# A change to a kernel

A Trainium2 kernel in Tile for eight cores. Each change is traced through the code before it is run; then its result is given, and at the end why.

## The inputs

From the reference program:

~~~python
kernel_name = 'mk_conv_seq_d2_conv_nchw512_r4_beae93'
~~~

The reference program's inputs, by name, type and shape, before any split over the cores:

~~~text
x: bfloat16 [16, 128, 32, 32]
L0_conv_norm_w: bfloat16 [128]
L0_conv_norm_b: bfloat16 [128]
L0_conv_qkv_w: bfloat16 [384, 128]
L0_conv_qkv_b: bfloat16 [384]
L0_conv_proj_w: bfloat16 [128, 128]
L0_conv_proj_b: bfloat16 [128]
L1_conv_norm1_w: bfloat16 [1, 128, 1, 1]
L1_conv_conv_w: bfloat16 [128, 128]
L1_conv_conv_b: bfloat16 [128]
L1_conv_norm2_w: bfloat16 [1, 128, 1, 1]
L1_conv_ffn_w1: bfloat16 [512, 128]
L1_conv_ffn_b1: bfloat16 [512]
L1_conv_ffn_w2: bfloat16 [128, 512]
L1_conv_ffn_b2: bfloat16 [128]
~~~

## The kernel

This version passes the check below.

~~~python
import concourse.bass as bass
import concourse.tile as tile
from concourse import mybir
from concourse.libnrt import (
    PhysicalAddress,
    get_dma_mask_from_physical,
    logical_to_physical_core_id,
)
F32 = mybir.dt.float32
BF16 = mybir.dt.bfloat16
I32 = mybir.dt.int32
ACTF = mybir.ActivationFunctionType
ALU = mybir.AluOpType
ET = mybir.EngineType
C = 128
L = 1024
NIMG = 2
BLOCKS = [(0, 0, 512), (0, 512, 512), (1, 0, 512), (1, 512, 256), (1, 768, 256)]
NB = len(BLOCKS)
LAG = 2
UG = 3
TAIL = [3, 2, 0, 4, 2, 3, 4, 2, 4, 3, 4, 2, 3, 1, 4, 0, 3, 4, 4, 2, 3, 1, 4, 2, 3, 4, 4, 3, 4]
SAFE = 82944.0
def input_shard_spec():
    return {"x": (("core_a", "core_b", "hbm"), None, None, None)}
def kernel(tc, ins, outs):
    nc = tc.nc
    ins = {k: v[tuple(slice(None) for _ in v.shape)] for k, v in ins.items()}
    out = outs[0][:, :, :, :]
    out_v = out.rearrange("(r i) c h w -> i c r (h w)", i=NIMG)
    x_v = ins["x"].rearrange("i c h w -> i c (h w)")
    from contextlib import ExitStack
    with ExitStack() as es:
        cst = es.enter_context(tc.tile_pool(name="cst", bufs=1))
        stg = es.enter_context(tc.tile_pool(name="stg", bufs=1))
        ppool = es.enter_context(tc.tile_pool(name="pp", bufs=6))
        wk = es.enter_context(tc.tile_pool(name="wk", bufs=2))
        wl = es.enter_context(tc.tile_pool(name="wl", bufs=1))
        fb = es.enter_context(tc.tile_pool(name="fb", bufs=2))
        ps_s = es.enter_context(
            tc.tile_pool(name="ps_s", bufs=2, space=bass.MemoryType.PSUM)
        )
        ps_m = es.enter_context(
            tc.tile_pool(name="ps_m", bufs=2, space=bass.MemoryType.PSUM)
        )
        def misc(shape=(C, 512), dt=F32):
            return ps_m.tile(list(shape), dt, name="misc", tag="m")
        def stile():
            return ps_s.tile([C, UG * 512], F32, name="sps", tag="s")
        recv = [stg.tile([C, 8, w], BF16, name=f"recv{b}") for b, (_, _, w) in enumerate(BLOCKS)]
        ysb = [stg.tile([C, w], BF16, name=f"ysb{b}") for b, (_, _, w) in enumerate(BLOCKS)]
        cc = es.enter_context(
            tc.collective(
                replica_groups=[list(range(8))],
                shared_outs=[r[:] for r in recv],
                sems=NB,
            )
        )
        ms = tc.manual_schedule(engines={ET.PE, ET.Activation, ET.DVE, ET.Pool})
        es.enter_context(ms)
        xs = [cst.tile([C, L], BF16, name=f"x{i}") for i in range(NIMG)]
        nc.sync.dma_start(out=xs[0][:, 0:512], in_=x_v[0, :, 0:512])
        nc.scalar.dma_start(out=xs[0][:, 512:1024], in_=x_v[0, :, 512:1024])
        qw_nat = cst.tile([C, 3, C], BF16, name="qw_nat")
        nc.sync.dma_start(
            out=qw_nat[:], in_=ins["L0_conv_qkv_w"].rearrange("(t p) c -> p t c", p=C)
        )
        NV = 7
        vecs = cst.tile([NV, C], BF16, name="vecs")
        vec_srcs = [
            ins["L0_conv_norm_w"],
            ins["L0_conv_norm_b"],
            ins["L0_conv_proj_b"],
            ins["L1_conv_conv_b"],
            ins["L1_conv_ffn_b2"],
            ins["L1_conv_norm1_w"].rearrange("a c h w -> (a c h w)"),
            ins["L1_conv_norm2_w"].rearrange("a c h w -> (a c h w)"),
        ]
        qb_row = cst.tile([1, 3 * C], BF16, name="qb_row")
        b1_row = cst.tile([1, 4 * C], BF16, name="b1_row")
        nc.scalar.dma_start(out=vecs[0:1, :], in_=vec_srcs[0][None, :])
        nc.sync.dma_start(out=vecs[1:2, :], in_=vec_srcs[1][None, :])
        nc.scalar.dma_start(out=qb_row[:], in_=ins["L0_conv_qkv_b"][None, :])
        nc.scalar.preload_act_table_set("exp_and_others")
        nc.sync.dma_start(out=xs[1][:], in_=x_v[1])
        for i in range(2, 7):
            nc.sync.dma_start(out=vecs[i : i + 1, :], in_=vec_srcs[i][None, :])
        nc.sync.dma_start(out=b1_row[:], in_=ins["L1_conv_ffn_b1"][None, :])
        pw_nat = cst.tile([C, C], BF16, name="pw_nat")
        nc.sync.dma_start(out=pw_nat[:], in_=ins["L0_conv_proj_w"])
        cw_nat = cst.tile([C, C], BF16, name="cw_nat")
        nc.sync.dma_start(out=cw_nat[:], in_=ins["L1_conv_conv_w"])
        w1_nat = cst.tile([C, 4, C], BF16, name="w1_nat")
        nc.sync.dma_start(
            out=w1_nat[:], in_=ins["L1_conv_ffn_w1"].rearrange("(t p) c -> p t c", p=C)
        )
        w2_nat = cst.tile([C, 4 * C], BF16, name="w2_nat")
        nc.sync.dma_start(out=w2_nat[:], in_=ins["L1_conv_ffn_w2"])
        ident = cst.tile([C, C], BF16, name="ident")
        identf = cst.tile([C, C], F32, name="identf")
        nc.gpsimd.memset(identf[:], 0.0)
        nc.gpsimd.affine_select(
            out=identf[:], in_=identf[:], compare_op=ALU.not_equal, fill=1.0, base=0,
            pattern=[[-1, C]], channel_multiplier=1,
        )
        neg_half = cst.tile([C, 8], F32, name="neg_half")
        nc.gpsimd.memset(neg_half[:], -0.5)
        vT = [cst.tile([C, 8, 8, 32], BF16, name=f"vT{i}") for i in range(NIMG)]
        pw_pad = cst.tile([C, 8, 32], BF16, name="pw_pad")
        mneg = cst.tile([C, 8, 8, 32], BF16, name="mneg")
        nc.gpsimd.memset(vT[0][:, :, :, 16:32], 1.0)
        nc.gpsimd.memset(pw_pad[:], 0.0)
        ones_b = cst.tile([C, C], BF16, name="ones_b")
        nc.vector.memset(ones_b[:], 1.0)
        ones_r = cst.tile([1, 512], BF16, name="ones_r")
        nc.vector.memset(ones_r[:], 1.0)
        mean_col = cst.tile([C, 1], BF16, name="mean_col")
        nc.vector.memset(mean_col[:], 1.0 / C)
        wqT = cst.tile([C, 8, 32], BF16, name="wqT")
        wkT = cst.tile([C, 8, 32], BF16, name="wkT")
        wvT = cst.tile([C, 8, 16], BF16, name="wvT")
        nc.vector.memset(wqT[:], 0.0)
        nc.vector.memset(wkT[:], 0.0)
        brow = cst.tile([1, 3, 8, 32], BF16, name="brow")
        nc.vector.memset(brow[:], 0.0)
        nc.vector.memset(brow[:, 1, :, 16:17], 1.0)
        nc.vector.tensor_copy(ident[:], identf[:])
        gsum = cst.tile([C, 32], F32, name="gsum")
        nc.vector.tensor_reduce(
            out=gsum[:], in_=identf[:].rearrange("p (g k) -> p g k", k=4),
            axis=mybir.AxisListType.X, op=ALU.add,
        )
        gmat = cst.tile([C, 32, 4], F32, name="gmat")
        nc.vector.tensor_scalar(
            out=gmat[:], in0=gsum[:, :, None].to_broadcast([C, 32, 4]),
            scalar1=0.25, scalar2=None, op0=ALU.mult,
        )
        hid = [cst.tile([C, L], BF16, name=f"hid{i}") for i in range(NIMG)]
        qT = [[cst.tile([C, L], BF16, name=f"q{i}{g}") for g in range(2)] for i in range(NIMG)]
        kT = [[cst.tile([C, L], BF16, name=f"k{i}{g}") for g in range(2)] for i in range(NIMG)]
        vcol = cst.tile([C, NV], F32, name="vcol")
        bcol = cst.tile([C, 6], F32, name="bcol")
        bvb = cst.tile([C, 2], BF16, name="bvb")
        pbias = cst.tile([C, 1], F32, name="pbias")
        pwT = cst.tile([C, 2, C], BF16, name="pwT")
        cwT = cst.tile([C, C], BF16, name="cwT")
        w1T = cst.tile([C, 4 * C], BF16, name="w1T")
        w2T = cst.tile([C, 4, C], BF16, name="w2T")
        dsel = cst.tile([C, 4], F32, name="dsel")
        hsel = cst.tile([C, 4], BF16, name="hsel")
        hselh = cst.tile([C, 4], F32, name="hselh")
        NW, NBB, PB, CB, B2, N1W, N2W = range(7)
        gnt = {}
        def gn_stats(i, h):
            if h == 0:
                gnt[i] = cst.tile([C, 2, 6], F32, name=f"bnst{i}")
            nc.vector.bn_stats(
                out=gnt[i][:, h, :], in_=xs[i][:, 512 * h : 512 * h + 512]
            )
        def gn_mm(i):
            st = gnt[i]
            mv = wk.tile([C, 2], F32, name="mv", tag="mv")
            nc.vector.bn_aggr(out=mv[:], in_=st[:].rearrange("p a b -> p (a b)"))
            st2 = wk.tile([C, 2], F32, name="st2", tag="st2")
            nc.vector.tensor_copy(st2[:, 0:1], mv[:, 0:1])
            nc.vector.scalar_tensor_tensor(
                out=st2[:, 1:2], in0=mv[:, 0:1], scalar=mv[:, 0:1], in1=mv[:, 1:2],
                op0=ALU.mult, op1=ALU.add,
            )
            gps = misc((C, 2))
            nc.tensor.matmul(
                gps[:], lhsT=gmat[:].rearrange("p g k -> p (g k)"), rhs=st2[:],
                start=True, stop=True,
            )
            gm = wk.tile([C, 4], F32, name="gm", tag="gm")
            nc.vector.tensor_copy(gm[:, 0:2], gps[:])
            nc.vector.scalar_tensor_tensor(
                out=gm[:, 2:3], in0=gm[:, 0:1], scalar=gm[:, 0:1], in1=gm[:, 1:2],
                op0=ALU.mult, op1=ALU.subtract,
            )
            nc.vector.tensor_scalar(
                out=gm[:, 2:3], in0=gm[:, 2:3], scalar1=-1.0, scalar2=1e-5,
                op0=ALU.mult, op1=ALU.add,
            )
            rs = wk.tile([C, 3], F32, name="rs", tag="rs")
            nc.gpsimd.tensor_tensor(
                out=rs[:, 0:1], in0=gm[:, 2:3], in1=neg_half[:, 0:1], op=ALU.pow
            )
            gnt[i] = (gm, rs)
        def gn_scale(i):
            gm, rs = gnt[i]
            nc.vector.tensor_tensor(
                out=rs[:, 1:2], in0=rs[:, 0:1], in1=vcol[:, NW : NW + 1], op=ALU.mult
            )
            nc.vector.scalar_tensor_tensor(
                out=rs[:, 2:3], in0=gm[:, 0:1], scalar=rs[:, 1:2],
                in1=vcol[:, NBB : NBB + 1], op0=ALU.mult, op1=ALU.subtract,
            )
            for h in range(2):
                nc.vector.tensor_scalar(
                    out=hid[i][:, 512 * h : 512 * h + 512],
                    in0=xs[i][:, 512 * h : 512 * h + 512],
                    scalar1=rs[:, 1:2], scalar2=rs[:, 2:3],
                    op0=ALU.mult, op1=ALU.subtract,
                )
        def qk_mm(dst_ps, i, s, g, c0, n):
            w = (wqT, wkT)[s]
            nc.tensor.matmul(
                dst_ps,
                lhsT=w[:, 4 * g : 4 * g + 4, :].rearrange("c h k -> c (h k)"),
                rhs=hid[i][:, c0 : c0 + n],
                start=True, stop=True,
            )
        def qk_evac(src_ps, i, s, g, c0, n, act=False):
            dst = (qT, kT)[s][i][g][:, c0 : c0 + n]
            bias = bcol[:, 2 * s + g : 2 * s + g + 1]
            if act:
                nc.scalar.activation(out=dst, in_=src_ps, func=ACTF.Identity, bias=bias)
            else:
                nc.vector.tensor_scalar(
                    out=dst, in0=src_ps, scalar1=bias, scalar2=None, op0=ALU.add,
                )
        gn_stats(0, 0)
        gn_stats(0, 1)
        gn_mm(0)
        tp = misc((C, 3, C), BF16)
        for t in range(3):
            nc.tensor.transpose(tp[:, t, :], qw_nat[:, t, :], ident[:])
        tpv = tp[:].rearrange("c t (a) -> c (t a)").rearrange("c (h k) -> c h k", k=48)
        sa = stile()
        vps = sa[:, 0:16].bitcast(BF16)
        nc.tensor.transpose(vps[:, 0:2], vecs[0:2, :], ident[0:2, 0:2])
        nc.vector.tensor_copy(vcol[:, 0:2], vps[:, 0:2])
        qbv = qb_row[:].rearrange("p (h k) -> p h k", k=48)
        for s in range(3):
            nc.vector.tensor_copy(brow[:, s, :, 0:16], qbv[:, :, 16 * s : 16 * s + 16])
        nc.vector.tensor_copy(wqT[:, :, 0:16], tpv[:, :, 0:16])
        nc.vector.tensor_copy(wkT[:, :, 0:16], tpv[:, :, 16:32])
        for s in range(3):
            for g in range(2):
                nc.tensor.matmul(
                    sa[:, 512 + 2 * s + g : 512 + 2 * s + g + 1],
                    lhsT=brow[:, s, 4 * g : 4 * g + 4, :].rearrange("p h k -> p (h k)"),
                    rhs=ones_b[0:1, 0:1],
                    start=True, stop=True,
                )
        gn_scale(0)
        nc.vector.tensor_copy(bcol[:], sa[:, 512:518])
        sb = stile()
        qk_mm(sb[:, 0:512], 0, 0, 0, 0, 512)
        qk_mm(sb[:, 512:1024], 0, 1, 0, 0, 512)
        qk_evac(sb[:, 0:256], 0, 0, 0, 0, 256, act=True)
        qk_evac(sb[:, 256:512], 0, 0, 0, 256, 256)
        qk_evac(sb[:, 512:768], 0, 1, 0, 0, 256, act=True)
        qk_evac(sb[:, 768:1024], 0, 1, 0, 256, 256)
        nc.vector.tensor_copy(wvT[:], tpv[:, :, 32:48])
        def f_qk(i, s, g, h):
            ps = misc()
            qk_mm(ps[:], i, s, g, 512 * h, 512)
            qk_evac(ps[:], i, s, g, 512 * h, 512)
        def f_v(i, half):
            ps = misc()
            for t in range(4):
                nc.tensor.matmul(
                    ps[:, 128 * t : 128 * t + 128],
                    lhsT=hid[i][:, 128 * (4 * half + t) : 128 * (4 * half + t) + 128],
                    rhs=wvT[:].rearrange("c h k -> c (h k)"),
                    start=True, stop=True,
                )
            nc.vector.tensor_copy(
                vT[i][:, 4 * half : 4 * half + 4, :, 0:16],
                ps[:].rearrange("p (s h k) -> p s h k", s=4, h=8),
            )
        flag = [cst.tile([1, 1], I32, name=f"flag{i}") for i in range(NIMG)]
        sqt = {}
        def f_square(i, s, g):
            src = (qT, kT)[s][i][g]
            t = wk.tile([C, L], BF16, name="sq", tag=f"sq{s}{g}", bufs=1)
            nc.vector.tensor_tensor(out=t[:], in0=src[:], in1=src[:], op=ALU.mult)
            sqt[(i, s, g)] = t
        def f_norms(i):
            ps = misc((C, 2, 2, 8, 4))
            for s in range(2):
                for g in range(2):
                    for t in range(8):
                        nc.tensor.matmul(
                            ps[:, s, g, t, :],
                            lhsT=sqt[(i, s, g)][:, 128 * t : 128 * t + 128],
                            rhs=hsel[:], start=True, stop=True,
                        )
            mx = wk.tile([C, 2], F32, name="nmx", tag="nmx")
            nc.vector.tensor_reduce(
                out=mx[:], in_=ps[:].rearrange("p s g t k -> p s (g t k)"),
                axis=mybir.AxisListType.X, op=ALU.max,
            )
            return mx
        def f_flag(i, mx):
            ps = misc((1, 2, C))
            for s in range(2):
                nc.tensor.matmul(
                    ps[:, s, :], lhsT=mx[:, s : s + 1], rhs=identf[:],
                    start=True, stop=True,
                )
            m2 = wk.tile([1, 4], F32, name="m2", tag="m2")
            nc.vector.tensor_reduce(
                out=m2[:, 0:2], in_=ps[:], axis=mybir.AxisListType.X, op=ALU.max,
            )
            nc.vector.tensor_tensor(
                out=m2[:, 2:3], in0=m2[:, 0:1], in1=m2[:, 1:2], op=ALU.mult
            )
            nc.vector.tensor_scalar(
                out=flag[i][:], in0=m2[:, 2:3], scalar1=SAFE, scalar2=None, op0=ALU.is_le,
            )
        def gen_pro0():
            f_v(0, 0)
            yield 1
            f_qk(0, 1, 0, 1)
            yield 1
            f_v(0, 1)
            yield 1
            f_qk(0, 0, 1, 0)
            yield 1
            f_qk(0, 1, 1, 0)
            nc.vector.tensor_reduce(
                out=hselh[:], in_=identf[:].rearrange("p (j k) -> p j k", k=32),
                axis=mybir.AxisListType.X, op=ALU.add,
            )
            nc.vector.tensor_copy(
                dsel[:], identf[:].rearrange("p (j k) -> p j k", k=32)[:, :, 16]
            )
            yield 1
            f_qk(0, 1, 1, 1)
            f_square(0, 1, 0)
            yield 1
            f_qk(0, 0, 0, 1)
            f_square(0, 1, 1)
            yield 1
            f_qk(0, 0, 1, 1)
            f_square(0, 0, 0)
            f_square(0, 0, 1)
            nc.vector.tensor_copy(hsel[:], hselh[:])
            yield 2
            mx = f_norms(0)
            yield 1
            f_flag(0, mx)
            yield 1
        def gen_w():
            vp = misc((C, 16), BF16)
            nc.tensor.transpose(vp[:, 0:NV], vecs[0:NV, :], ident[0:NV, 0:NV])
            nc.vector.tensor_copy(vcol[:, 2:NV], vp[:, 2:NV])
            nc.vector.tensor_copy(
                pw_pad[:, :, 0:16], pw_nat[:].rearrange("o (h k) -> o h k", k=16)
            )
            yield 1
            pp = misc((C, 2, C), BF16)
            for g in range(2):
                nc.tensor.transpose(
                    pp[:, g, :],
                    pw_pad[:, 4 * g : 4 * g + 4, :].rearrange("o h k -> o (h k)"),
                    ident[:],
                )
            nc.vector.tensor_copy(pwT[:], pp[:])
            nc.vector.tensor_copy(bvb[:], bcol[:, 4:6])
            yield 2
            pb = misc((C, 1))
            for g in range(2):
                nc.tensor.matmul(
                    pb[:], lhsT=pwT[:, g, :], rhs=bvb[:, g : g + 1],
                    start=(g == 0), stop=(g == 1),
                )
            nc.vector.tensor_tensor(
                out=pbias[:], in0=pb[:], in1=vcol[:, PB : PB + 1], op=ALU.add
            )
            yield 1
            cp = misc((C, C), BF16)
            nc.tensor.transpose(cp[:], cw_nat[:], ident[:])
            nc.vector.tensor_copy(cwT[:], cp[:])
            yield 1
            wp = misc((C, 4, C), BF16)
            for t in range(4):
                nc.tensor.transpose(wp[:, t, :], w1_nat[:, t, :], ident[:])
            nc.vector.tensor_scalar(
                out=w1T[:], in0=wp[:].rearrange("c t h -> c (t h)"),
                scalar1=vcol[:, N2W : N2W + 1], scalar2=None, op0=ALU.mult,
            )
            yield 1
            wp2 = misc((C, 4, C), BF16)
            for t in range(4):
                nc.tensor.transpose(wp2[:, t, :], w2_nat[:, C * t : C * t + C], ident[:])
            nc.vector.tensor_copy(w2T[:], wp2[:])
            yield 1
        def gen_img1():
            nc.gpsimd.memset(vT[1][:, :, :, 16:32], 1.0)
            nc.gpsimd.memset(mneg[:], 0.0)
            gn_stats(1, 0)
            gn_stats(1, 1)
            yield 1
            gn_mm(1)
            yield 2
            gn_scale(1)
            yield 2
            for g in range(2):
                for s in range(2):
                    for h in range(2):
                        f_qk(1, s, g, h)
                        yield 1
                    f_square(1, s, g)
                f_v(1, g)
                yield 1
            yield 1
            mx = f_norms(1)
            yield 2
            f_flag(1, mx)
            yield 1
        def put_max(i):
            mxs = fb.tile([C, 8, 8], F32, name="mxs", tag="mxs", bufs=1)
            for g in range(2):
                for j in range(4):
                    rows = slice(32 * j, 32 * j + 32)
                    for tt in range(8):
                        sp = stile()
                        for h in range(2):
                            nc.tensor.matmul(
                                sp[:, 512 * h : 512 * h + 512],
                                lhsT=qT[i][g][rows, 128 * tt : 128 * tt + 128],
                                rhs=kT[i][g][rows, 512 * h : 512 * h + 512],
                                start=True, stop=True,
                            )
                        hd = 4 * g + j
                        nc.vector.tensor_reduce(
                            out=mxs[:, tt, hd : hd + 1], in_=sp[:, 0:1024],
                            axis=mybir.AxisListType.X, op=ALU.max,
                        )
            nc.vector.tensor_scalar(
                out=mneg[:, :, :, 16], in0=mxs[:], scalar1=-1.0, scalar2=None,
                op0=ALU.mult,
            )
            for g in range(2):
                sp = stile()
                for tt in range(8):
                    nc.tensor.matmul(
                        sp[:, 128 * tt : 128 * tt + 128],
                        lhsT=mneg[:, tt, 4 * g : 4 * g + 4, :].rearrange("p h k -> p (h k)"),
                        rhs=ident[:], start=True, stop=True,
                    )
                nc.vector.tensor_tensor(
                    out=qT[i][g][:], in0=sp[:, 0:1024], in1=qT[i][g][:], op=ALU.add
                )
        an_t = {}
        def gen_norm(b, g, pv):
            w = BLOCKS[b][2]
            nt = w // C
            pvs = wk.tile([C, 512], F32, name="pvs", tag="pvs")
            nc.vector.tensor_copy(pvs[:, 0:w], pv[:, 0:w])
            yield 1
            dps = misc((C, 4, 4))
            for t in range(nt):
                nc.tensor.matmul(
                    dps[:, t, :], lhsT=pvs[:, C * t : C * t + C], rhs=dsel[:],
                    start=True, stop=True,
                )
            rt = wk.tile([C, 4, 4], F32, name="rt", tag="rt")
            nc.vector.reciprocal(rt[:, 0:nt], dps[:, 0:nt])
            rx = wk.tile([C, 4, 4, 32], F32, name="rx", tag="rx")
            nc.gpsimd.tensor_copy(
                rx[:, 0:nt], rt[:, 0:nt, :, None].to_broadcast([C, nt, 4, 32])
            )
            yield 2
            rb = misc()
            for t in range(nt):
                nc.tensor.matmul(
                    rb[:, C * t : C * t + C],
                    lhsT=rx[:, t].rearrange("p j k -> p (j k)"),
                    rhs=identf[:], start=True, stop=True,
                )
            an = wk.tile([C, 512], BF16, name=f"an{g}", tag=f"an{g}")
            nc.vector.tensor_tensor(
                out=an[:, 0:w], in0=pvs[:, 0:w], in1=rb[:, 0:w], op=ALU.mult
            )
            an_t[(b, g)] = an
            yield 2
        def rms(b, src, nm, wcol=None):
            w = BLOCKS[b][2]
            nt = w // C
            sq = wk.tile([C, 512], BF16, name="rsq", tag="rsq")
            nc.vector.tensor_tensor(out=sq[:, 0:w], in0=src[:], in1=src[:], op=ALU.mult)
            yield 2
            mp = misc((C, 4))
            for t in range(nt):
                nc.tensor.matmul(
                    mp[:, t : t + 1], lhsT=sq[:, C * t : C * t + C], rhs=mean_col[:],
                    start=True, stop=True,
                )
            me = wk.tile([C, 4], F32, name="me", tag="me")
            nc.vector.tensor_scalar(
                out=me[:, 0:nt], in0=mp[:, 0:nt], scalar1=1e-8, scalar2=None, op0=ALU.add
            )
            rr = wk.tile([C, 4], BF16, name="rr", tag="rr")
            nc.gpsimd.tensor_tensor(
                out=rr[:, 0:nt], in0=me[:, 0:nt], in1=neg_half[:, 0:nt], op=ALU.pow
            )
            yield 3
            rb = misc()
            for t in range(nt):
                nc.tensor.matmul(
                    rb[:, C * t : C * t + C],
                    lhsT=rr[:, t : t + 1].to_broadcast([C, C]),
                    rhs=ident[:], start=True, stop=True,
                )
            xn = wl.tile([C, w], BF16, name=f"xn{nm}{b}")
            if wcol is None:
                nc.vector.tensor_tensor(out=xn[:], in0=src[:], in1=rb[:, 0:w], op=ALU.mult)
            else:
                nc.vector.scalar_tensor_tensor(
                    out=xn[:], in0=src[:], scalar=wcol, in1=rb[:, 0:w],
                    op0=ALU.mult, op1=ALU.mult,
                )
            rms_out[(b, nm)] = xn
        rms_out = {}
        def gen_l1(b):
            i, t0, w = BLOCKS[b]
            pp = misc()
            for g in range(2):
                nc.tensor.matmul(
                    pp[:, 0:w], lhsT=pwT[:, g, :], rhs=an_t[(b, g)][:, 0:w],
                    start=(g == 0), stop=(g == 1),
                )
            x1 = wl.tile([C, w], F32, name=f"x1{b}")
            nc.vector.scalar_tensor_tensor(
                out=x1[:], in0=pp[:, 0:w], scalar=pbias[:], in1=xs[i][:, t0 : t0 + w],
                op0=ALU.add, op1=ALU.add,
            )
            yield from rms(b, x1, "a", vcol[:, N1W : N1W + 1])
            yield "gate"
            h1 = wl.tile([C, w], BF16, name=f"h1{b}")
            nc.scalar.activation(out=h1[:], in_=rms_out[(b, "a")][:], func=ACTF.Gelu)
            yield 1
            cp = misc()
            nc.tensor.matmul(cp[:, 0:w], lhsT=cwT[:], rhs=h1[:], start=True, stop=True)
            x2 = wl.tile([C, w], F32, name=f"x2{b}")
            nc.vector.scalar_tensor_tensor(
                out=x2[:], in0=cp[:, 0:w], scalar=vcol[:, CB : CB + 1], in1=x1[:],
                op0=ALU.add, op1=ALU.add,
            )
            yield from rms(b, x2, "b")
            yield "gate"
            xn2 = rms_out[(b, "b")]
            h2 = wl.tile([C, 4, w], BF16, name=f"h2{b}")
            per = UG * 512 // w
            for t0_ in range(0, 4, per):
                n = min(per, 4 - t0_)
                fp = stile()
                for t in range(n):
                    o = fp[:, w * t : w * t + w]
                    nc.tensor.matmul(
                        o, lhsT=b1_row[:, C * (t0_ + t) : C * (t0_ + t) + C],
                        rhs=ones_r[:, 0:w], start=True, stop=False,
                    )
                    nc.tensor.matmul(
                        o, lhsT=w1T[:, C * (t0_ + t) : C * (t0_ + t) + C], rhs=xn2[:],
                        start=False, stop=True,
                    )
                nc.scalar.activation(
                    out=h2[:, t0_ : t0_ + n, :].rearrange("p t w -> p (t w)"),
                    in_=fp[:, 0 : n * w], func=ACTF.Gelu,
                )
            yield 2
            yp = misc()
            for t in range(4):
                nc.tensor.matmul(
                    yp[:, 0:w], lhsT=w2T[:, t, :], rhs=h2[:, t, :],
                    start=(t == 0), stop=(t == 3),
                )
            nc.vector.scalar_tensor_tensor(
                out=ysb[b][:], in0=yp[:, 0:w], scalar=vcol[:, B2 : B2 + 1], in1=x2[:],
                op0=ALU.add, op1=ALU.add,
            )
            send(b)
        def send(b):
            i, t0, w = BLOCKS[b]
            cols = slice(t0, t0 + w)
            for arm in tc.SwitchCoreId([ET.Pool, ET.SP]):
                rank = arm.logical % 8
                base = arm.logical - rank
                phys = [
                    logical_to_physical_core_id(base + r, arm.node_id_4)
                    for r in range(8)
                ]
                me = arm.pa.phys
                if rank == 0:
                    cc.wait_entry_barrier(synchronizes=[recv[b][:]])
                    nc.sync.dma_start(out=out_v[i, :, 0, cols], in_=ysb[b][:])
                    total = sum(
                        get_dma_mask_from_physical(phys[r], me).bit_count()
                        for r in range(1, 8)
                    )
                    cc.wait_inc(cc.sems[b], total, acquire=[recv[b][:]])
                    nc.sync.dma_start(
                        out=out_v[i, :, 1:8, cols], in_=recv[b][:, 1:8, :]
                    )
                else:
                    pa = PhysicalAddress.from_phys(phys[0], node_id=arm.node_id_4)
                    cc.remote_dma(
                        recv[b][:, rank, :], ysb[b][:],
                        remote_sem=cc.sems[b], pid=pa.pnc, routing_id=pa.rid,
                        dma_engine_mask=get_dma_mask_from_physical(me, phys[0]),
                    )
        def warm_up(sp, cols):
            nc.tensor.matmul(
                sp[:, 0:cols], lhsT=ones_b[:], rhs=kT[0][0][:, 0:cols],
                start=True, stop=True,
            )
        units = [
            (b, g, sg, j)
            for b in range(NB) for g in range(2)
            for sg in range(8 * BLOCKS[b][2] // 512) for j in range(4)
        ]
        groups = [units[n : n + UG] for n in range(0, len(units), UG)]
        NS = len(groups)
        ptiles = {}
        pvt = {}
        last_step = {}
        for n, grp in enumerate(groups):
            for u in grp:
                last_step[u[0]] = n
        def emit_s(n, pt=None, warm=0):
            sp = stile()
            if warm:
                warm_up(sp, warm)
            for u, (b, g, sg, j) in enumerate(groups[n]):
                i, t0, w = BLOCKS[b]
                for k in range(512 // w):
                    st = sg * (512 // w) + k
                    nc.tensor.matmul(
                        sp[:, 512 * u + w * k : 512 * u + w * k + w],
                        lhsT=kT[i][g][32 * j : 32 * j + 32, 128 * st : 128 * st + 128],
                        rhs=qT[i][g][32 * j : 32 * j + 32, t0 : t0 + w],
                        start=True, stop=True,
                    )
            if pt is None:
                pt = ppool.tile([C, UG * 512], BF16, name="pt", tag="pt")
            w = 512 * len(groups[n])
            nc.scalar.activation(
                out=pt[:, 0:w], in_=sp[:, 0:w], func=ACTF.Exp, scale=0.25
            )
            return pt
        def emit_pv(n, pt):
            for u, (b, g, sg, j) in enumerate(groups[n]):
                i, t0, w = BLOCKS[b]
                if (b, g) not in pvt:
                    pvt[(b, g)] = misc()
                pv = pvt[(b, g)]
                for k in range(512 // w):
                    st = sg * (512 // w) + k
                    nc.tensor.matmul(
                        pv[32 * j : 32 * j + 32, 0:w],
                        lhsT=vT[i][:, st, 4 * g + j, :],
                        rhs=pt[:, 512 * u + w * k : 512 * u + w * k + w],
                        start=(st == 0), stop=(st == 7),
                        skip_group_check=True,
                    )
                    if (st, j) == (7, 3):
                        post.append((b, g, pv))
        post = []
        fill = {}
        gated = {}
        def add(name, gen, n, prio):
            fill[name] = [gen, n, prio]
        def run(name, n):
            f = fill[name]
            r = next(f[0], "end")
            if r == "end":
                del fill[name]
            elif r == "gate":
                gated[name] = fill.pop(name)
            else:
                f[1] = n + r
            return r
        def open_gate(name, n):
            f = gated.pop(name)
            f[1] = n
            f[2] = 30 + name
            fill[name] = f
        def chain(b, g, pv):
            yield from gen_norm(b, g, pv)
            if g == 1:
                yield from gen_l1(b)
        def do_post(n):
            while post:
                b, g, pv = post.pop(0)
                name = b if g == 1 else (b, 0)
                add(name, chain(b, g, pv), n, -1)
                run(name, n)
                if g == 1:
                    fill[name][2] = b
        def fillers(n, k):
            for _ in range(k):
                ready = [(f[2], f[1], nm) for nm, f in fill.items() if f[1] <= n]
                if not ready:
                    return
                nm = min(ready, key=lambda r: r[0:2])[2]
                run(nm, n)
        G0 = 11
        G1 = 39
        MID = 62
        add("pro0", gen_pro0(), 0, -2)
        for n in range(NS):
            ptiles[n] = emit_s(n, warm=512 if n > 2 else 0)
            if n >= LAG:
                emit_pv(n - LAG, ptiles.pop(n - LAG))
            nb = len(post)
            do_post(n)
            if not nb:
                fillers(n, 1 if n else 2)
            if n == 4:
                add("w", gen_w(), n, 20)
            if n == 12:
                add("i1", gen_img1(), n, -0.5)
            if n == G0:
                safe = nc.values_load(
                    flag[0][:], engines=[ET.PE, ET.DVE, ET.Activation],
                    min_val=0, max_val=1,
                    skip_runtime_bounds_check_because="result of a comparison",
                )
                with tc.If(safe == 0, preferred_fallthrough_block=False):
                    put_max(0)
                    for r in range(G0 + 1):
                        if r in ptiles:
                            emit_s(r, ptiles[r])
                        else:
                            pt = fb.tile([C, UG * 512], BF16, name="rpt", tag="rpt")
                            emit_s(r, pt)
                            emit_pv(r, pt)
            if n == G1:
                assert "i1" not in fill
                safe = nc.values_load(
                    flag[1][:], engines=[ET.PE, ET.DVE],
                    min_val=0, max_val=1,
                    skip_runtime_bounds_check_because="result of a comparison",
                )
                with tc.If(safe == 0, preferred_fallthrough_block=False):
                    put_max(1)
            if n == MID:
                for nm in sorted(gated):
                    open_gate(nm, n)
                    run(nm, n)
        for n in range(NS - LAG, NS):
            emit_pv(n, ptiles.pop(n))
        do_post(NS)
        for nm in [z for z in fill if isinstance(z, tuple)]:
            while nm in fill:
                run(nm, NS)
        for b in TAIL:
            if b in gated:
                open_gate(b, NS)
            run(b, NS)
        assert not fill and not gated, (list(fill), list(gated))
~~~

## The check

Each version is built for the chip and then run in the instruction-level simulator with its race detector on. The run must end, and the outputs must be finite and agree with the reference within bounds. A version can fail by a data race, a semaphore race, a deadlock, NaN or inf, wrong values, a read of memory that it has not written, or a refusal by the build. The simulator fills memory that was never written with NaN and refuses most reads of bytes that still belong to an earlier tile. Tile gives a tile its slot at its first write; tiles of one tag take their slots in the order in which the code first writes them, while other ready work may be reordered; a deadlock over slots is found when the kernel is built.

## Change 1, to the kernel above

~~~diff
--- before.py
+++ after.py
@@ -20,6 +20,7 @@
 LAG = 2
 UG = 3
 TAIL = [3, 2, 0, 4, 2, 3, 4, 2, 4, 3, 4, 2, 3, 1, 4, 0, 3, 4, 4, 2, 3, 1, 4, 2, 3, 4, 4, 3, 4]
+WARM = (4, 12)
 SAFE = 82944.0
 def input_shard_spec():
     return {"x": (("core_a", "core_b", "hbm"), None, None, None)}
@@ -107,11 +108,14 @@
         nc.gpsimd.memset(neg_half[:], -0.5)
         vT = [cst.tile([C, 8, 8, 32], BF16, name=f"vT{i}") for i in range(NIMG)]
         pw_pad = cst.tile([C, 8, 32], BF16, name="pw_pad")
-        mneg = cst.tile([C, 8, 8, 32], BF16, name="mneg")
+        mneg = cst.tile([C, 4, 4, 32], BF16, name="mneg")
         nc.gpsimd.memset(vT[0][:, :, :, 16:32], 1.0)
+        nc.gpsimd.memset(mneg[:], 0.0)
         nc.gpsimd.memset(pw_pad[:], 0.0)
         ones_b = cst.tile([C, C], BF16, name="ones_b")
         nc.vector.memset(ones_b[:], 1.0)
+        junk = cst.tile([C, 512], BF16, name="junk")
+        nc.vector.memset(junk[:], 0.0)
         ones_r = cst.tile([1, 512], BF16, name="ones_r")
         nc.vector.memset(ones_r[:], 1.0)
         mean_col = cst.tile([C, 1], BF16, name="mean_col")
@@ -146,7 +150,7 @@
         cwT = cst.tile([C, C], BF16, name="cwT")
         w1T = cst.tile([C, 4 * C], BF16, name="w1T")
         w2T = cst.tile([C, 4, C], BF16, name="w2T")
-        dsel = cst.tile([C, 4], F32, name="dsel")
+        dsel = cst.tile([C, 4], BF16, name="dsel")
         hsel = cst.tile([C, 4], BF16, name="hsel")
         hselh = cst.tile([C, 4], F32, name="hselh")
         NW, NBB, PB, CB, B2, N1W, N2W = range(7)
@@ -167,6 +171,9 @@
                 out=st2[:, 1:2], in0=mv[:, 0:1], scalar=mv[:, 0:1], in1=mv[:, 1:2],
                 op0=ALU.mult, op1=ALU.add,
             )
+            gnt[i] = st2
+        def gn_mm2(i):
+            st2 = gnt[i]
             gps = misc((C, 2))
             nc.tensor.matmul(
                 gps[:], lhsT=gmat[:].rearrange("p g k -> p (g k)"), rhs=st2[:],
@@ -220,9 +227,20 @@
                 nc.vector.tensor_scalar(
                     out=dst, in0=src_ps, scalar1=bias, scalar2=None, op0=ALU.add,
                 )
+        def warm_up(sp, cols):
+            nc.tensor.matmul(
+                sp[:, 0:cols], lhsT=ones_b[:], rhs=junk[:, 0:cols],
+                start=True, stop=True,
+            )
+        wt = stile()
+        for r in range(10):
+            warm_up(wt, 256)
         gn_stats(0, 0)
         gn_stats(0, 1)
         gn_mm(0)
+        gn_mm2(0)
+        for r in range(WARM[0]):
+            warm_up(wt, 128)
         tp = misc((C, 3, C), BF16)
         for t in range(3):
             nc.tensor.transpose(tp[:, t, :], qw_nat[:, t, :], ident[:])
@@ -244,6 +262,8 @@
                     rhs=ones_b[0:1, 0:1],
                     start=True, stop=True,
                 )
+        for r in range(WARM[1]):
+            warm_up(wt, 128)
         gn_scale(0)
         nc.vector.tensor_copy(bcol[:], sa[:, 512:518])
         sb = stile()
@@ -254,6 +274,14 @@
         qk_evac(sb[:, 512:768], 0, 1, 0, 0, 256, act=True)
         qk_evac(sb[:, 768:1024], 0, 1, 0, 256, 256)
         nc.vector.tensor_copy(wvT[:], tpv[:, :, 32:48])
+        nc.vector.tensor_reduce(
+            out=hselh[:], in_=identf[:].rearrange("p (j k) -> p j k", k=32),
+            axis=mybir.AxisListType.X, op=ALU.add,
+        )
+        nc.vector.tensor_copy(hsel[:], hselh[:])
+        nc.vector.tensor_copy(
+            dsel[:], identf[:].rearrange("p (j k) -> p j k", k=32)[:, :, 16]
+        )
         def f_qk(i, s, g, h):
             ps = misc()
             qk_mm(ps[:], i, s, g, 512 * h, 512)
@@ -271,34 +299,45 @@
                 vT[i][:, 4 * half : 4 * half + 4, :, 0:16],
                 ps[:].rearrange("p (s h k) -> p s h k", s=4, h=8),
             )
-        flag = [cst.tile([1, 1], I32, name=f"flag{i}") for i in range(NIMG)]
+        flag = [cst.tile([1, 1], I32, name=f"flag{i}") for i in range(NIMG + 1)]
+        nmx = [cst.tile([C, 2, 2, 2], F32, name=f"nmx{i}") for i in range(NIMG)]
         sqt = {}
-        def f_square(i, s, g):
+        def f_square(i, s, g, h):
+            if (i, s, g) not in sqt:
+                sqt[(i, s, g)] = wk.tile([C, L], BF16, name="sq", tag=f"sq{s}{g}", bufs=1)
+            cols = slice(512 * h, 512 * h + 512)
             src = (qT, kT)[s][i][g]
-            t = wk.tile([C, L], BF16, name="sq", tag=f"sq{s}{g}", bufs=1)
-            nc.vector.tensor_tensor(out=t[:], in0=src[:], in1=src[:], op=ALU.mult)
-            sqt[(i, s, g)] = t
-        def f_norms(i):
-            ps = misc((C, 2, 2, 8, 4))
-            for s in range(2):
-                for g in range(2):
-                    for t in range(8):
-                        nc.tensor.matmul(
-                            ps[:, s, g, t, :],
-                            lhsT=sqt[(i, s, g)][:, 128 * t : 128 * t + 128],
-                            rhs=hsel[:], start=True, stop=True,
-                        )
-            mx = wk.tile([C, 2], F32, name="nmx", tag="nmx")
-            nc.vector.tensor_reduce(
-                out=mx[:], in_=ps[:].rearrange("p s g t k -> p s (g t k)"),
-                axis=mybir.AxisListType.X, op=ALU.max,
-            )
-            return mx
-        def f_flag(i, mx):
+            nc.vector.tensor_tensor(
+                out=sqt[(i, s, g)][:, cols], in0=src[:, cols], in1=src[:, cols],
+                op=ALU.mult,
+            )
+        def f_norm(i, parts):
+            ps = misc((C, len(parts), 4, 4))
+            for n_, (s, g, h) in enumerate(parts):
+                for t in range(4):
+                    c0 = 512 * h + 128 * t
+                    nc.tensor.matmul(
+                        ps[:, n_, t, :], lhsT=sqt[(i, s, g)][:, c0 : c0 + 128],
+                        rhs=hsel[:], start=True, stop=True,
+                    )
+            for n_, (s, g, h) in enumerate(parts):
+                nc.vector.tensor_reduce(
+                    out=nmx[i][:, s, g, h : h + 1],
+                    in_=ps[:, n_].rearrange("p t k -> p (t k)"),
+                    axis=mybir.AxisListType.X, op=ALU.max,
+                )
+        def f_flag1(parts):
+            mc = wk.tile([C, 2], BF16, name="mc", tag="mc")
+            for s, ap in enumerate(parts):
+                nc.vector.tensor_reduce(
+                    out=mc[:, s : s + 1], in_=ap, axis=mybir.AxisListType.X, op=ALU.max
+                )
+            return mc
+        def f_flag2(fl, mc):
             ps = misc((1, 2, C))
             for s in range(2):
                 nc.tensor.matmul(
-                    ps[:, s, :], lhsT=mx[:, s : s + 1], rhs=identf[:],
+                    ps[:, s, :], lhsT=mc[:, s : s + 1], rhs=ident[:],
                     start=True, stop=True,
                 )
             m2 = wk.tile([1, 4], F32, name="m2", tag="m2")
@@ -309,41 +348,45 @@
                 out=m2[:, 2:3], in0=m2[:, 0:1], in1=m2[:, 1:2], op=ALU.mult
             )
             nc.vector.tensor_scalar(
-                out=flag[i][:], in0=m2[:, 2:3], scalar1=SAFE, scalar2=None, op0=ALU.is_le,
-            )
+                out=fl[:], in0=m2[:, 2:3], scalar1=SAFE, scalar2=None, op0=ALU.is_le,
+            )
+        def all_norms(i):
+            return [nmx[i][:, s].rearrange("p g h -> p (g h)") for s in range(2)]
         def gen_pro0():
             f_v(0, 0)
-            yield 1
+            yield 0
             f_qk(0, 1, 0, 1)
+            f_square(0, 0, 0, 0)
+            f_square(0, 1, 0, 0)
+            f_square(0, 1, 0, 1)
+            yield 1
+            f_qk(0, 0, 1, 0)
+            yield 1
+            f_qk(0, 1, 1, 0)
+            yield 1
+            f_norm(0, [(0, 0, 0), (1, 0, 0), (1, 0, 1)])
+            mc = f_flag1([nmx[0][:, 0, 0, 0:1], nmx[0][:, 1, 0, :]])
+            yield 1
+            f_qk(0, 1, 1, 1)
+            f_flag2(flag[2], mc)
             yield 1
             f_v(0, 1)
-            yield 1
-            f_qk(0, 0, 1, 0)
-            yield 1
-            f_qk(0, 1, 1, 0)
-            nc.vector.tensor_reduce(
-                out=hselh[:], in_=identf[:].rearrange("p (j k) -> p j k", k=32),
-                axis=mybir.AxisListType.X, op=ALU.add,
-            )
-            nc.vector.tensor_copy(
-                dsel[:], identf[:].rearrange("p (j k) -> p j k", k=32)[:, :, 16]
-            )
-            yield 1
-            f_qk(0, 1, 1, 1)
-            f_square(0, 1, 0)
+            f_square(0, 1, 1, 0)
+            f_square(0, 1, 1, 1)
             yield 1
             f_qk(0, 0, 0, 1)
-            f_square(0, 1, 1)
-            yield 1
+            yield 0
             f_qk(0, 0, 1, 1)
-            f_square(0, 0, 0)
-            f_square(0, 0, 1)
-            nc.vector.tensor_copy(hsel[:], hselh[:])
-            yield 2
-            mx = f_norms(0)
-            yield 1
-            f_flag(0, mx)
-            yield 1
+            yield 1
+            f_norm(0, [(1, 1, 0), (1, 1, 1)])
+            f_square(0, 0, 0, 1)
+            f_square(0, 0, 1, 0)
+            f_square(0, 0, 1, 1)
+            yield 1
+            f_norm(0, [(0, 0, 1), (0, 1, 0), (0, 1, 1)])
+            mc = f_flag1(all_norms(0))
+            yield 1
+            f_flag2(flag[0], mc)
         def gen_w():
             vp = misc((C, 16), BF16)
             nc.tensor.transpose(vp[:, 0:NV], vecs[0:NV, :], ident[0:NV, 0:NV])
@@ -391,11 +434,12 @@
             yield 1
         def gen_img1():
             nc.gpsimd.memset(vT[1][:, :, :, 16:32], 1.0)
-            nc.gpsimd.memset(mneg[:], 0.0)
             gn_stats(1, 0)
             gn_stats(1, 1)
             yield 1
             gn_mm(1)
+            yield 1
+            gn_mm2(1)
             yield 2
             gn_scale(1)
             yield 2
@@ -404,53 +448,59 @@
                     for h in range(2):
                         f_qk(1, s, g, h)
                         yield 1
-                    f_square(1, s, g)
+                        f_square(1, s, g, h)
                 f_v(1, g)
+                yield 2
+                f_norm(1, [(0, g, 0), (0, g, 1)])
                 yield 1
-            yield 1
-            mx = f_norms(1)
-            yield 2
-            f_flag(1, mx)
-            yield 1
-        def put_max(i):
-            mxs = fb.tile([C, 8, 8], F32, name="mxs", tag="mxs", bufs=1)
-            for g in range(2):
+                f_norm(1, [(1, g, 0), (1, g, 1)])
+                yield 1
+            mc = f_flag1(all_norms(1))
+            yield 1
+            f_flag2(flag[1], mc)
+        def put_max(i, parts):
+            for g, hf in parts:
+                mxs = fb.tile([C, 4, 4], F32, name="mxs", tag="mxs")
                 for j in range(4):
                     rows = slice(32 * j, 32 * j + 32)
-                    for tt in range(8):
+                    for tt in range(4):
+                        t0 = 512 * hf + 128 * tt
                         sp = stile()
                         for h in range(2):
                             nc.tensor.matmul(
                                 sp[:, 512 * h : 512 * h + 512],
-                                lhsT=qT[i][g][rows, 128 * tt : 128 * tt + 128],
+                                lhsT=qT[i][g][rows, t0 : t0 + 128],
                                 rhs=kT[i][g][rows, 512 * h : 512 * h + 512],
                                 start=True, stop=True,
                             )
-                        hd = 4 * g + j
                         nc.vector.tensor_reduce(
-                            out=mxs[:, tt, hd : hd + 1], in_=sp[:, 0:1024],
+                            out=mxs[:, tt, j : j + 1], in_=sp[:, 0:1024],
                             axis=mybir.AxisListType.X, op=ALU.max,
                         )
-            nc.vector.tensor_scalar(
-                out=mneg[:, :, :, 16], in0=mxs[:], scalar1=-1.0, scalar2=None,
-                op0=ALU.mult,
-            )
-            for g in range(2):
+                nc.vector.tensor_scalar(
+                    out=mneg[:, :, :, 16], in0=mxs[:], scalar1=-1.0, scalar2=None,
+                    op0=ALU.mult,
+                )
                 sp = stile()
-                for tt in range(8):
+                for tt in range(4):
                     nc.tensor.matmul(
                         sp[:, 128 * tt : 128 * tt + 128],
-                        lhsT=mneg[:, tt, 4 * g : 4 * g + 4, :].rearrange("p h k -> p (h k)"),
+                        lhsT=mneg[:, tt].rearrange("p h k -> p (h k)"),
                         rhs=ident[:], start=True, stop=True,
                     )
-                nc.vector.tensor_tensor(
-                    out=qT[i][g][:], in0=sp[:, 0:1024], in1=qT[i][g][:], op=ALU.add
-                )
+                qs = qT[i][g][:, 512 * hf : 512 * hf + 512]
+                nc.vector.tensor_tensor(out=qs, in0=sp[:, 0:512], in1=qs, op=ALU.add)
+        def unless_safe(fl, engines):
+            safe = nc.values_load(
+                fl[:], engines=engines, min_val=0, max_val=1,
+                skip_runtime_bounds_check_because="result of a comparison",
+            )
+            return tc.If(safe == 0, preferred_fallthrough_block=False)
         an_t = {}
         def gen_norm(b, g, pv):
             w = BLOCKS[b][2]
             nt = w // C
-            pvs = wk.tile([C, 512], F32, name="pvs", tag="pvs")
+            pvs = wk.tile([C, 512], BF16, name="pvs", tag="pvs")
             nc.vector.tensor_copy(pvs[:, 0:w], pv[:, 0:w])
             yield 1
             dps = misc((C, 4, 4))
@@ -461,7 +511,7 @@
                 )
             rt = wk.tile([C, 4, 4], F32, name="rt", tag="rt")
             nc.vector.reciprocal(rt[:, 0:nt], dps[:, 0:nt])
-            rx = wk.tile([C, 4, 4, 32], F32, name="rx", tag="rx")
+            rx = wk.tile([C, 4, 4, 32], BF16, name="rx", tag="rx")
             nc.gpsimd.tensor_copy(
                 rx[:, 0:nt], rt[:, 0:nt, :, None].to_broadcast([C, nt, 4, 32])
             )
@@ -471,7 +521,7 @@
                 nc.tensor.matmul(
                     rb[:, C * t : C * t + C],
                     lhsT=rx[:, t].rearrange("p j k -> p (j k)"),
-                    rhs=identf[:], start=True, stop=True,
+                    rhs=ident[:], start=True, stop=True,
                 )
             an = wk.tile([C, 512], BF16, name=f"an{g}", tag=f"an{g}")
             nc.vector.tensor_tensor(
@@ -605,11 +655,6 @@
                         remote_sem=cc.sems[b], pid=pa.pnc, routing_id=pa.rid,
                         dma_engine_mask=get_dma_mask_from_physical(me, phys[0]),
                     )
-        def warm_up(sp, cols):
-            nc.tensor.matmul(
-                sp[:, 0:cols], lhsT=ones_b[:], rhs=kT[0][0][:, 0:cols],
-                start=True, stop=True,
-            )
         units = [
             (b, g, sg, j)
             for b in range(NB) for g in range(2)
@@ -669,6 +714,7 @@
         def run(name, n):
             f = fill[name]
             r = next(f[0], "end")
+            print('LOG', n, name, r)
             if r == "end":
                 del fill[name]
             elif r == "gate":
@@ -700,8 +746,8 @@
                     return
                 nm = min(ready, key=lambda r: r[0:2])[2]
                 run(nm, n)
-        G0 = 11
-        G1 = 39
+        G0 = 5
+        G1 = 40
         MID = 62
         add("pro0", gen_pro0(), 0, -2)
         for n in range(NS):
@@ -711,19 +757,14 @@
             nb = len(post)
             do_post(n)
             if not nb:
-                fillers(n, 1 if n else 2)
-            if n == 4:
+                fillers(n, 2 if n in (0, 6) else 1)
+            if n == 9:
                 add("w", gen_w(), n, 20)
-            if n == 12:
+            if n == 9:
                 add("i1", gen_img1(), n, -0.5)
             if n == G0:
-                safe = nc.values_load(
-                    flag[0][:], engines=[ET.PE, ET.DVE, ET.Activation],
-                    min_val=0, max_val=1,
-                    skip_runtime_bounds_check_because="result of a comparison",
-                )
-                with tc.If(safe == 0, preferred_fallthrough_block=False):
-                    put_max(0)
+                with unless_safe(flag[2], [ET.PE, ET.DVE, ET.Activation]):
+                    put_max(0, [(0, 0)])
                     for r in range(G0 + 1):
                         if r in ptiles:
                             emit_s(r, ptiles[r])
@@ -731,15 +772,17 @@
                             pt = fb.tile([C, UG * 512], BF16, name="rpt", tag="rpt")
                             emit_s(r, pt)
                             emit_pv(r, pt)
+            if n == 9:
+                assert "pro0" not in fill, "pro0"
+                with unless_safe(flag[0], [ET.PE, ET.DVE]):
+                    put_max(0, [(1, 0), (0, 1), (1, 1)])
             if n == G1:
-                assert "i1" not in fill
-                safe = nc.values_load(
-                    flag[1][:], engines=[ET.PE, ET.DVE],
-                    min_val=0, max_val=1,
-                    skip_runtime_bounds_check_because="result of a comparison",
-                )
-                with tc.If(safe == 0, preferred_fallthrough_block=False):
-                    put_max(1)
+                assert "i1" not in fill, "i1"
+                with unless_safe(flag[1], [ET.PE, ET.DVE]):
+                    put_max(1, [(0, 0), (0, 1)])
+            if n == G1 + 5:
+                with unless_safe(flag[1], [ET.PE, ET.DVE]):
+                    put_max(1, [(1, 0), (1, 1)])
             if n == MID:
                 for nm in sorted(gated):
                     open_gate(nm, n)
~~~

### Trace

1. The diff, hunk by hunk.
- `WARM` constant; `mneg` becomes [C,4,4,32], its memset moves to the front; new `junk` [C,512] BF16, zeroed on DVE.
- `dsel` becomes BF16.
- `gn_mm` splits into `gn_mm` and `gn_mm2`; `gnt[i]` holds `st2` between them.
- `warm_up` moves up and reads `junk`; new `wt = stile()` (tag "s"), warmed at three places.
- `hselh`, `hsel`, `dsel` are built before the main loop.
- `f_square` works by half; `f_norm`, `f_flag1`, `f_flag2`, `nmx`, `flag[2]` and BF16 `mc` are new.
- `gen_pro0` is reordered, `gen_img1` lengthened, `put_max` works by parts.
- `pvs` and `rx` become BF16.
- `G0` 5, `G1` 40; "w" added at n=9 (was 4), "i1" at 9 (was 12); new `If` blocks at 9 and 45; a print.

2. Tag "s" has two slots of three banks. `wt` takes one, `sa` the other. `sb` is first written after the last `warm_up(wt, 128)`, so `wt` is free by then. `emit_s(0)` needs `sa`'s slot, whose last reader `nc.vector.tensor_copy(bcol[:], sa[:, 512:518])` is already issued. Tags s and m together are 6+2 banks, as before. No cycle.

3. Operands. `dps` multiplies BF16 `pvs` by BF16 `dsel`; `rb` multiplies BF16 `rx` by `ident`; `f_flag2` multiplies BF16 `mc` by `ident`. All are SBUF pairs of one dtype writing F32 PSUM. `mc` is the BF16 output of a reduction with `op=ALU.max`, which selects and does not add. Whether the builder objects to a narrow max is not shown; the Trainium skill does not say.

4. Run `gen_pro0`. n=0 takes two calls: f_v(0,0), then k g0 h1 with three squares. n=1: q g1 h0. n=2: k g1 h0. n=3: f_norm and `mc`. n=4: k g1 h1 and `f_flag2(flag[2], mc)`. n=5: f_v(0,1). n=6 takes two calls (q g0 h1, q g1 h1). n=7: norm and squares. n=8: norm and `mc`. n=9: `f_flag2(flag[0], mc)`, and the generator ends in the same call. Is flag[2] written before the `If` at n=5? Yes, at n=4. `assert "pro0" not in fill` holds at 9. The eight (s,g,h) entries of `nmx[0]` are all written before `all_norms(0)`.

5. Redo at n=5: `ptiles` holds 4 and 5; groups 0 to 3 (units 0..11, st 0..2) are redone with `start=(st == 0)`, which restarts each accumulation. Group 10 (units 30,31,32) is the first with g=1, after the n=9 `If`. Image 1 begins at unit 128, group 42, after n=40; its g=1 begins at unit 160, group 53, after n=45. `put_max` order is sound.

6. The filler schedule decides when "w" runs. `fillers` runs one ready item per step, taking the smallest (priority, time). Priorities: (b,0) chains −1, "i1" −0.5, chain b has b, "w" 20. Steps with a post run no filler. Question: does `gen_w` write `pwT` and `pbias` before `gen_l1(0)` reads them?

7. From n=10, with "i1" and "w" both ready:
- n=10 i1 (stats), 11 i1 (`gn_mm`).
- 12: PV of group 10 contains unit 31, so post; chain (0,0) starts.
- 13 (0,0), 14 i1 (`gn_mm2`, next 16), 15 (0,0), 16 i1 (`gn_scale`, next 18), 17 (0,0) ends.
- 18..21 i1, four `f_qk`; 22 i1 (`f_v`, next 24).
- 23: PV of group 21 contains unit 63, so post; chain 0 starts, priority 0, next 24.
- 24, 25 i1 norms; 26..29 i1 `f_qk`; 30 i1 `f_v`, next 32.
- 31: chain 0 (priority 0) beats "w" (20); its `dps` step, next 33.
- 32 i1.
- 33: PV of group 31 contains unit 95, so post; (1,0) starts.
- 34 (1,0), 35 i1, 36 (1,0), 37 i1 (`mc`), 38 (1,0) ends, 39 i1 writes flag[1] and ends.
So the assert at `G1` = 40 holds, but "w" has run zero times.

8. Continue. n=40: chain 0 (ready since 33) runs the `rb`/`an` step, `yield 2`, next 42. n=41: only "w" is ready; its first step writes `vcol[:, 2:NV]` and `pw_pad`, next 42. n=42: chain 0 and "w" are both ready; no post falls here, since unit 127 is in group 42, whose PV is at n=44. Priority 0 wins. The chain leaves `gen_norm`, and with `g == 1` enters `gen_l1(0)` in the same call.

9. Its first statements are `nc.tensor.matmul(pp[:, 0:w], lhsT=pwT[:, g, :], ...)` and a DVE op with `scalar=pbias[:]`. Who writes these? Only `nc.vector.tensor_copy(pwT[:], pp[:])` in the second step of `gen_w` and `out=pbias[:]` in the third. Neither has been emitted. `pwT` comes from `cst` with no memset. The engines are under manual schedule, so emission order stands, and a dependency tracker cannot make a read wait for a write that is coded later.

10. Does the same count clear the old version? There "w" was added at n=4; `pro0` had `yield 2` at n=6, so "w" ran at 7, again at 11 (`pwT`), and at 19 (`pbias`), while chain 0 began at 23. The old slack is real, and the new start at n=9 removes it. The count discriminates between the two.

11. Weighing: slots, flags, redo and dtypes close. The certain fault is the starvation of "w": `gen_l1(0)` reads `pwT` and `pbias`, which nothing has written. It depends on Python emission order, not on timing. NaN would be the consequence if the read were allowed, but the unwritten read comes first. Forecast: a read of never-written memory, possibly caught while building.

Verdict before the run: it reads memory that it has not written, or goes out of bounds (chance of passing: 3 in 100).

### Result

The version read memory that it had not written, or went out of bounds.

~~~text
concourse.bass_interp.WorkerFailure: Worker process crashed during simulation: 1 (exit code 1), 2 (exit code 1), 3 (exit code 1), 4 (exit code 1), 5 (exit code 1), 6 (exit code 1), 7 (exit code 1), 8 (exit code 1)
Worker 1 raised RuntimeError: Attempt to read data for sbuf tensor pwT_211 (id: 57) accessed memory that's uninitialized
(The other workers' errors are in this exception's `raised`, and on stderr.)
~~~

## Trying a fix

Step 9 found it, on the counts of steps 7 and 8: `pwT_211` is the `pwT` that `gen_l1(0)` reads unwritten at n=42. The repair must supply filler turns for "w" without taking any from "i1", whose end at 39 leaves `G1` no slack; its late start can stay.

~~~diff
--- before.py
+++ after.py
@@ -758,5 +758,5 @@
             do_post(n)
             if not nb:
-                fillers(n, 2 if n in (0, 6) else 1)
+                fillers(n, 2 if n in (0, 6) or 10 <= n <= 20 else 1)
             if n == 9:
                 add("w", gen_w(), n, 20)
~~~

"w" now runs at 10, 11, 14, 16, 18 and 19 and ends at 20, so `pwT` is written at 11 and `pbias` at 14. "i1" still ends at 39, and chain 0 still enters `gen_l1` at 42, so `TAIL` keeps its counts. Every `misc` tile of "w" is evacuated in its own step, beside one held `pv`. The remaining risk is a fault hidden so far, such as the BF16 normalisation or the new `If` blocks. Chance of passing: 87 in 100.

The patched version passed the check.

The pass bears out the starvation of "w"; it tests no part of the change alone, and the patched version was not run on a chip. The patch cures the fault by moving the writers ahead of the reader, and gives up single filler turns at some steps. An explicit `run("w", n)` could also supply the turns.

The first try's "leaves `G1` no slack" is false: `fillers` precedes the assert at n=40, so one step is spare.

## Why change 1 failed

The deciding rule is that in straight code a dependency tracker cannot make a read wait for a write that is coded later, so `pwT`, which only this core's own instructions write, needs its write coded before the matmul that reads it. It comes from the code and the message: under the manual schedule the order in which the generators are advanced is the order of the instructions.

Before the change only spare turns protected these lines: "w" wrote `pwT` at n=19 and `pbias` at 40, and `gen_l1(0)` came at 43. A chip would be harmed: the projection would multiply by whatever SBUF held (not run).

The trace in hindsight. The forecast was right, by the real cause; steps 7 to 9 decided it, and their recount holds.

Step 10 is right that the old version had slack, but two of its statements are false. "`pro0` had `yield 2` at n=6, so "w" ran at 7, again at 11 (`pwT`), and at 19 (`pbias`)": that yield falls at n=7, and "w" ran at 8, 19 and 40, with `gen_l1(0)` at 43, so the slack over `pbias` was three steps. "the new start at n=9 removes it": `pro0` takes every filler step through n=9, so starting "w" at 4 would change nothing. The lost turns come from the gapless `pro0` and the earlier, longer "i1". The patched version keeps the start at n=9 and passes.

Step 3's doubt about the BF16 max is settled: the build accepted it.

To carry over. When a change lengthens, advances or closes gaps in generators that share a priority-driven filler loop, replay the loop by hand and check that each lower-priority generator's writes are emitted before the first step that reads them.
